# A change to a kernel

A Trainium2 kernel in raw Bass. Each change is traced through the code before it is run; then its result is given, and at the end why.

## The inputs

From the reference program:

~~~python
kernel_name = 'mk_gnn_preln_d2_gnn_r8_d3d61d'
~~~

The reference program's inputs, by name, type and shape:

~~~text
x: float32 [1250, 1024]
src: int32 [20000]
dst: int32 [20000]
edge_weight: float32 [20000]
L0_gnn_wenc: float32 [500, 1024]
L0_gnn_benc: float32 [500]
L0_gnn_wdec: float32 [1024, 500]
L0_gnn_bdec: float32 [1024]
L0_gnn_conv_weight: float32 [500, 500]
L0_gnn_lin_weight: float32 [500, 500]
L1_gnn_W: float32 [1024, 1024]
L1_gnn_b: float32 [1024]
~~~

## The kernel

This version passes the check below. Parts that the changes do not touch are left out, as marked.

~~~python
import itertools
from contextlib import ExitStack
import concourse.bass as bass
from concourse import mybir
ALU = mybir.AluOpType
ACT = mybir.ActivationFunctionType
AX = mybir.AxisListType.X
F32 = mybir.dt.float32
F32R = mybir.dt.float32r
F16 = mybir.dt.float16
BF16 = mybir.dt.bfloat16
I32 = mybir.dt.int32
U32 = mybir.dt.uint32
NODES, D, F, EDGES = 1250, 1024, 500, 20000
P = 128
T = 10
KD = D // P
KF = 4
FP = KF * P
B = 2 * P
NB = 5
S = 500
NS = 3
W = 25
NW = NODES // W
WS = S // W
WC = W * T
SUB = 5
SD = W // SUB
KC = SD * T
ROWS = NODES // SD
EP = 125
RG = ROWS // EP
ALIGN = 16
ROW = 128
HC = EDGES // ALIGN // EP
CH = EDGES // EP
RING = 3
UNITS = 4
STG = 4
XBANKS = 6
LATE = 2
XRING = 6
WPARTS = 3
LAG = 2
SIGS = 4
FIRST = 6
AHEAD = 2
OPEN = 4.0
PAIR = 2
HSCALE = 1024.0
MAGIC = 12582912.0
EPS = 1e-5
KEY, SLO, W1, W2, W3 = range(5)
QS = ((0, 4), (4, 8), (8, 10))
HK = KD // 2
LEFTS = 4
ZCOLS = 2 * P * NB
PRODUCTS = (
    ((0, 1), (1, 0), 0, (0, 0)),
    ((0, 0), (0, 0), 1, (0, 0)),
    ((0, 0), None, 1, (1, 0)),
    ((1, 0), (0, 0), 1, (1, 1)),
    ((0, 1), (1, 1), 1, (0, 1)),
    ((0, 0), (0, 1), 2, (1, 1)),
    ((1, 1), (1, 0), 2, (1, 0)),
)
NP = len(PRODUCTS)
FINAL = {out: p for p, (_, _, _, out) in enumerate(PRODUCTS)}
CHAIN = {p: max([q for q in range(p) if PRODUCTS[q][2] == PRODUCTS[p][2]], default=None) for p in range(NP)}
LEFT_SUMS = {2: ((0, 0), (1, 0), (0, 0)), 4: ((0, 1), (0, 1), (0, 0)), 5: ((0, 0), (1, 1), (0, 0))}
RIGHT_SUMS = (
    ((0, 0), (0, 1), (0, 0), -1, 0),
    ((0, 1), (1, 1), (0, 1), -1, 0),
    (None, (1, 1), (0, 0), -1, 1),
    ((1, 0), (1, 0), (1, 1), -1, 2),
    ((1, 0), (1, 0), (0, 0), 1, 5),
)
def tile_rows(t):
    return min(P, NODES - P * t)
def feat_rows(f):
    return min(P, F - P * f)
def block_cols(b):
    return min(B, NODES - B * b)
def agg_cols(n):
    return min(S, NODES - S * n)
def schedule():
    def turn(b):
        return [("t", b, q) for q in range(KD // 2)]
    def statistics(b):
        return [("stats", 2 * b), ("stats", 2 * b + 1), ("var", 2 * b, 2 * b + 2), ("scale", 2 * b, 2 * b + 2)]
    def norms(b):
        return [("norm", 2 * b), ("norm", 2 * b + 1)]
    def encoder(b):
        return [("e", b, f) for f in range(KF)]
    def mix(*lists):
        return [s for _, _, s in sorted(((j + 0.5) / len(l), i, s) for i, l in enumerate(lists) for j, s in enumerate(l))]
    cut_we = [("cut", "we", k) for k in range(KD)]
# ... lines 99 to 103 left out
    steps = statistics(0)[:3] + [("starts",), ("idents",)] + statistics(0)[3:] + norms(0) + statistics(1)[:3] + cut_we[:1]
# ... lines 105 to 119 left out
    def due(w):
        return w + OPEN * (NW - w) / NW
# ... lines 122 to 166 left out
                steps += [("cut", "wd", k // 2)]
        if n + 1 < NS:
            steps += [("raw", n + 1)]
        steps += [("s", n)]
    assert not turned
    for t in range(T):
        steps += [("p", t), ("stats1", t), ("roots1", t), ("norm1", t)]
        if t:
            steps += [("h1lo", t - 1)]
    steps += [("h1lo", T - 1), ("load", "w1", 1)]
    steps += [("layer1",), ("bias",)]
    shares = [("share", t) for t in range(T)]
    products = [(p, b) for p in range(NP) for b in range(NB)]
    for b in range(NB):
        for f in range(KD):
            steps += [("z", b, f)]
            if b < 3 and f % 2:
                steps += shares[:1]
                shares = shares[1:]
            if b in (1, 2) and f >= KD - HK:
                steps += [("right", b - 1, f - KD + HK)]
        steps += [("fold", b)]
        if b >= NB - LEFTS + 1:
            steps += [("left", *products[b - NB + LEFTS - 1])]
    steps += [("load", "w1", 0)]
    for i, (p, b) in enumerate(products):
        steps += [("sum", *s) for s in products[i + LEFTS:i + LEFTS + 1] if s[0] in LEFT_SUMS]
        steps += [("left", *s) for s in products[i + LEFTS - 1:i + LEFTS]]
        if b < HK:
            steps += [("mix", j, b) for j, m in enumerate(RIGHT_SUMS) if m[4] == p]
            if 1 < p + 1 < NP and p:
                steps += [("right", p + 1, b)]
        steps += [("o", p, b)]
    return steps
def build(nc, x, edge_rows, heads_dst, nat_src, nat_dst, nat_w,
          wenc, benc, wdec, wconv, wlin, w1, b1, out):
    adj = nc.dram_tensor("adj_scratch", (P, NW, WC), F32).ap()
    rest = nc.dram_tensor("rest_scratch", (P, T, NODES), F16).ap()
    STEPS = schedule()
    banks_of, before_in_bank, accs, frees, his, last, turns = {}, {}, {}, {}, {}, {}, {}
    def bank_for(g, first, n):
        i = turns.get((first, n), 0)
        turns[first, n] = i + 1
        banks_of[g] = first + i % n
        before_in_bank[g] = last.get(banks_of[g])
        last[banks_of[g]] = g
    dense = (0, XBANKS)
    for s in STEPS:
# ... lines 215 to 220 left out
        elif s[0] in ("t", "e", "g", "z", "bias", "edges"):
# ... lines 222 to 233 left out
            for g in [s] if parts is None else [(*s, i) for i in range(parts)]:
                accs[g] = len(accs)
                if s[0] != "z":
                    frees[g] = len(frees)
                if s[0] in ("t", "g", "s"):
                    his[g] = len(his)
    nth = {(p, b): p * NB + b for p in range(NP) for b in range(NB)}
    sums = {s: i + 1 for i, s in enumerate([s for s in STEPS if s[0] in ("fold", "sum")])}
    mixes = {s[1:]: i + 1 for i, s in enumerate([s for s in STEPS if s[0] == "mix"])}
    cuts = {s: i for i, s in enumerate([s for s in STEPS if s[0] == "cut"])}
    with ExitStack() as ctx:
        base = (nc.sbuf_base + 31) // 32 * 32
        def at(name, shape, dt, off):
            n = 1
            for s in shape[1:]:
                n *= s
            assert base + off + n * (2 if dt in (F16, BF16) else 4) <= nc.sbuf_usable_end, name
            return nc.alloc_sbuf_tensor_at(name, shape, dt, offset=base + off)
        def sem(name):
            return ctx.enter_context(nc.semaphore(name))
        top = [0]
        def small(name, shape, dt):
            n = 1
            for s in shape[1:]:
                n *= s
            off = top[0]
            top[0] += (n * (2 if dt in (F16, BF16) else 4) + 31) // 32 * 32
            return at(name, shape, dt, off)
# ... lines 262 to 297 left out
        R_HT = (top[0] + 31) // 32 * 32
        R_C = R_HT + 40000
        R_H0T = R_HT + 4 * KD * ZCOLS + 4 * 8192 + 1024
        R_STG = R_H0T + 32768
        R_RAW = R_STG + 4000 + SIGS * B * 4
        R_G = R_RAW + 20000
        R_OX = R_G + 40960
        R_X = R_OX + (RING * SUB * (256 + 8 * KC) + 31) // 32 * 32
        R_END = R_X + 4 * 4096
# ... lines 307 to 322 left out
        before = at("before", [EP, HC, ROWS], F16, R_C)
# ... lines 324 to 336 left out
        wd = [at("wd_hi", [P, KF, D], F32R, R_C + 16384), at("wd_lo", [P, KF, D], F32R, R_C)]
        x1_at = [4096 * i for i in range(4)] + [R_RAW - R_H0T + 3616 + 4096 * i for i in range(4)] + [R_RAW - R_H0T - 480, 16384]
        x1 = [at(f"x1_{t}", [P, D], F32, R_H0T + o) for t, o in enumerate(x1_at)]
        relu1 = at("relu1", [P, 2, D], F32, R_H0T + 20480)
        b1_bc = at("b1_bc", [P, D], F32, R_H0T + 29696)
        bt = at("bt", [P, D], F32, R_H0T + 33792)
        assert R_H0T + 58368 <= R_G
        h1 = [at("h1_hi", [P, T, D], F16, R_G), at("h1_lo", [P, T, D], F16, R_G + 20480)]
        zs = at("zs", [P, KD, ZCOLS], F32, R_HT)
        quarter = {h: at(f"w1_{h[0]}{h[1]}", [P, HK, D // 2], F32, R_G + 16384 * h[0] + 8192 * h[1]) for h in itertools.product(range(2), range(2))}
        right_at = R_HT + 4 * KD * ZCOLS
        right = [[at(f"right{i}{j}", [P, HK, D // 2], F32R, right_at + 16384 * i + 8192 * j) for j in range(2)] for i in range(2)]
        right_whole = [at(f"right_whole{i}", [P, HK, D // 2], F32, right_at + 16384 * i + 8192) for i in range(2)]
        left_at = R_H0T + 20480
        left = [at(f"left{j}", [P, LEFTS, HK, P], F32R, left_at + 2048 * LEFTS * j) for j in range(2)]
        assert right_at + 32768 <= R_H0T and left_at + 4096 * LEFTS <= R_RAW - 480
        cut_of = {
            "we": (at("we_raw", [P, KD, F], F32, R_G + 16000), we),
            "wc": (at("wc_raw", [P, KF, F], F32, R_X + 8000), wc),
            "wl": (at("wl_raw", [P, KF, F], F32, R_H0T + 8000), wl),
            "wd": (at("wd_raw", [P, KF, D], F32, R_C), wd),
        }
        bank = [ctx.enter_context(nc.psum_tensor(f"bank{i}", [128, 512], F32)) for i in range(8)]
        wbank = bank[XBANKS:]
        heads_in = sem("heads_in")
        before_ready = sem("before_ready")
        rows_in = sem("rows_in")
        benc_in = sem("benc_in")
        b1_in = sem("b1_in")
        x_in = [sem(f"x_in{t}") for t in range(T)]
        cut_in = {n: sem(f"{n}_in") for n in ("wc", "wl", "wd")}
        we_in = [sem(f"we_in{i}") for i in range(2)]
        w1_in = {h: sem(f"w1_in{h[0]}{h[1]}") for h in quarter}
        first_in = [sem(f"first_in{i}") for i in range(2)]
        zs_ready = sem("zs_ready")
        pad_ready = sem("pad_ready")
        summed = sem("summed")
        left_hi = sem("left_hi")
        left_ready = sem("left_ready")
        mixed = sem("mixed")
        right_hi = sem("right_hi")
        right_ready = sem("right_ready")
        raw_in = [sem(f"raw_in{n}") for n in range(NS)]
# ... lines 380 to 435 left out
        block = ctx.enter_context(nc.Block())
        def acc_done(eng, g):
            eng.wait_ge(acc_ready, accs[g] + 1)
        def hi_done(eng, g):
            eng.wait_ge(hi_ready, his[g] + 1)
        def read_done(eng, g):
            if g[0] == "z":
                eng.wait_ge(zs_ready, KD * g[1] + g[2] + 1)
            else:
                eng.wait_ge(bank_free, frees[g] + 1)
        def cut_done(eng, name, k):
            eng.wait_ge(cut_ready[name], k + 1)
        def cut_lo(eng, ops, s):
            raw_w, parts = cut_of[s[1]]
            eng.wait_ge(cut_hi, cuts[s] + 1)
            ops.tensor_tensor(parts[1][:, s[2], :], raw_w[:, s[2], :], parts[0][:, s[2], :].bitcast(F32),
                              ALU.subtract).then_inc(cut_ready[s[1]], 1)
        def loaded(eng, name, k):
            eng.wait_ge(we_in[k * 2 // KD] if name == "we" else cut_in[name], 16)
        def side(b, place):
            t, h = place
            return zs[:, HK * h:HK * (h + 1), P * (2 * b + t):P * (2 * b + t + 1)]
        def right_side(p):
            h = PRODUCTS[p][1]
            return right_whole[p % 2] if p < 2 or h is None else quarter[h]
        def left_free(eng, p, b):
            i = nth[p, b] - LEFTS
            if i >= 0:
                acc_done(eng, ("o", i // NB, i % NB))
        def right_free(eng, p):
            if p >= 2:
                acc_done(eng, ("o", p - 2, NB - 1))
        @block.sync
        def _(sp):
            def rows(a, t):
                return a[P * t:P * t + tile_rows(t), :]
            def load_raw(n, done):
                sp.dma_start(raw[:, 0:agg_cols(n) // W, :, :].rearrange("p w s d -> p w (s d)"),
                             adj[:, WS * n:WS * n + agg_cols(n) // W, :]).then_inc(done, 16)
            sp.dma_start(heads_i[:], heads_dst).then_inc(heads_in, 16)
            for t in range(XRING):
# ... lines 477 to 482 left out
            for s in STEPS:
# ... lines 484 to 487 left out
                elif s[0] == "general":
                    for i in range(STG):
                        sp.wait_ge(stage_out[i], 16 * len(range(i, NW, STG)))
                    sp.wait_ge(missed_ready, 1)
                    m = sp.value_load(missed[0:1, 0:1], min_val=0, max_val=1)
# ... lines 493 to 505 left out
                elif s == ("load", "wc"):
                    acc_done(sp, ("t", NB - 1, KD // 2 - 1))
                    sp.dma_start(cut_of["wc"][0][:], wconv.rearrange("(k p) f -> p k f", p=P)).then_inc(cut_in["wc"], 16)
                elif s == ("load", "wl"):
                    acc_done(sp, ("e", NB - 1, KF - 1))
                    sp.dma_start(cut_of["wl"][0][:], wlin.rearrange("(k p) f -> p k f", p=P)).then_inc(cut_in["wl"], 16)
                elif s[:2] == ("load", "w1"):
                    def fourth(h):
                        return w1[512 * h[0]:512 * (h[0] + 1), 512 * h[1]:512 * (h[1] + 1)].rearrange("(k p) f -> p k f", p=P)
                    if s[2]:
                        acc_done(sp, ("p", T - 1, 1))
                        for i in range(2):
                            sp.dma_start(right_whole[i][:], fourth(PRODUCTS[i][1])).then_inc(first_in[i], 16)
                    else:
                        acc_done(sp, ("z", NB - 1, KD - 1))
                        for h in ((0, 0), (0, 1), (1, 1), (1, 0)):
                            sp.dma_start(quarter[h][:], fourth(h)).then_inc(w1_in[h], 16)
                elif s[0] == "raw":
                    n = s[1]
                    if n:
                        sp.wait_ge(unit_ready, T * n)
                    else:
                        for i in range(STG):
                            sp.wait_ge(stage_out[i], 16 * len(range(i, WS, STG)))
                    load_raw(n, raw_in[n])
                elif s == ("load", "wd"):
# ... lines 532 to 543 left out
                elif s[0] == "layer1":
                    read_done(sp, ("p", T - 1, 1))
                    m = sp.value_load(missed[0:1, 0:1], min_val=0, max_val=1)
                    with sp.If(m != 0):
# ... lines 548 to 552 left out
                        acc_done(sp, ("bias",))
                        for b in range(NB):
                            if b:
                                acc_done(sp, ("z", b - 1, KD - 1))
                            sp.dma_start(a2_rest[:, :, 0:block_cols(b)], rest[:, :, B * b:B * b + block_cols(b)]).then_inc(rest_in, 16)
                            sp.wait_ge(rest_in, 16 * (NB + b + 1))
                    sp.wait_ge(stage_ready, NW)
                elif s[0] == "o":
                    p, b = s[1:]
                    t, i = PRODUCTS[p][3]
                    if FINAL[t, i] == p:
                        half = slice(512 * i, 512 * (i + 1))
                        read_done(sp, s)
                        sp.dma_start(rows(out, 2 * b + t)[:, half], x1[2 * b + t][0:tile_rows(2 * b + t), half]).then_inc(out_done, 16)
            sp.wait_ge(out_done, 16 * 2 * T)
        @block.gpsimd
        def _(pool):
            def iota(o, pattern, first, step):
                nc.gpsimd.iota(o, pattern, base=first, channel_multiplier=step,
                               allow_small_or_imprecise_dtypes=True).then_inc(iotas, 1)
            iota(lane[:], [[1, 128]], 0, 0)
            iota(pcol[:], [[0, 1]], 0, 1)
            iota(firsts[:], [[SD, ROWS]], 0, 0)
            nc.gpsimd.memset(mv[:], 1.0).then_inc(iotas, 1)
            iota(wbase[:], [[-SD * EP, RG]], 0, -SD)
            iota(iota_s[:], [[1, 128]], 0, 0)
            iota(iota_k[:], [[1, WC]], 1, 0)
            nc.gpsimd.memset(epsc[:], EPS).then_inc(iotas, 1)
            nc.gpsimd.memset(ones[:], 1.0).then_inc(iotas, 1)
            nc.gpsimd.memset(ones16[:], 1.0).then_inc(iotas, 1)
            nc.gpsimd.memset(minus_half[:], -0.5).then_inc(iotas, 1)
            pool.wait_ge(iotas, 11)
            nc.gpsimd.memset(hT[0][96:128, KF - 1, :].bitcast(F32), 1.0).then_inc(bias_rows, 1)
            nc.gpsimd.memset(hT[1][96:128, KF - 1, :].bitcast(F32), 0.0).then_inc(bias_rows, 1)
            pool.wait_ge(bias_rows, 2)
            for s in STEPS:
                if s[0] == "starts":
                    pool.wait_ge(starts_ready, 1)
                    for j in range(RG):
                        nc.gpsimd.indirect_dma_start(edges[:, j, :, :].rearrange("p f e -> p (f e)"), None, edge_rows,
                                                     bass.IndirectOffsetOnAxis(ap=start[:, j:j + 1], axis=0)).then_inc(rows_in, 16)
                elif s[0] == "var":
                    t0, t1 = s[1:]
                    pool.wait_ge(var_ready, t0 // 2 + 1)
                    nc.gpsimd.tensor_tensor(std[:, t0:t1], dis[:, t0:t1], minus_half[:, 0:t1 - t0], ALU.pow).then_inc(power_ready, 1)
                elif s[0] == "general":
                    pool.wait_ge(missed_ready, 1)
                    m = pool.value_load(missed[0:1, 0:1], min_val=0, max_val=1)
                    with pool.If(m != 0):
                        pool.wait_ge(stage_ready, NW)
                        nc.gpsimd.memset(dacc[:], 0.0).then_inc(gen_deg, 1)
                        with pool.Fori(0, NW) as w:
                            pool.wait_ge(gen_deg, w + 1)
                            pool.wait_ge(gen_stage, 3 * w + 3)
                            nc.gpsimd.tensor_tensor(dacc[:], dacc[:], stage[:, 1, :], ALU.add).then_inc(gen_deg, 1)
                        pool.wait_ge(gen_deg, NW + 1)
                    pool.wait_ge(stage_ready, NW)
                elif s == ("load", "w1", 1):
                    acc_done(pool, ("p", T - 1, 1))
                    nc.gpsimd.memset(zs[:, :, NODES:ZCOLS], 0.0).then_inc(pad_ready, 1)
                elif s[0] == "share":
                    t = s[1]
                    n = tile_rows(t)
                    pool.wait_ge(bt_ready, t + 1)
                    pool.wait_ge(h1_ready, T)
                    nc.gpsimd.tensor_tensor(x1[t][0:n, :], x1[t][0:n, :], bt[0:n, :], ALU.add).then_inc(xo_ready, 1)
        @block.scalar
        def _(act):
            act.wait_ge(iotas, 11)
            nc.scalar.activation(csum[:, 0:1], epsc[:], ACT.Sigmoid)
            for s in STEPS:
# ... lines 624 to 637 left out
                elif s[0] == "cut":
                    raw_w, parts = cut_of[s[1]]
                    loaded(act, s[1], s[2])
                    nc.scalar.copy(parts[0][:, s[2], :], raw_w[:, s[2], :]).then_inc(cut_hi, 1)
                elif s[0] == "t":
                    b, q = s[1:]
# ... lines 644 to 662 left out
                elif s[0] == "g":
                    t = s[1]
                    n = tile_rows(t)
                    acc_done(act, s)
                    nc.scalar.copy(g_[0][0:n, t, :], bank[banks_of[s]][0:n, 0:F]).then_inc(hi_ready, 1)
                elif s[0] == "parts":
                    act.wait_ge(rows_in, 16 * RG)
# ... lines 670 to 672 left out
                    nc.scalar.copy(df, edges[:, :, 1, :])
                    nc.scalar.copy(sf, edges[:, :, 0, :]).then_inc(parts_ready, 1)
                elif s[0] == "edges":
                    act.wait_ge(cap_acc, 1)
# ... lines 677 to 679 left out
                elif s[0] == "win":
                    w = s[1]
                    act.wait_ge(pair_used, w + 1)
                    o = wbank[w % 2][:, 0:2 * WC].rearrange("p (i c s d) -> p c i s d", i=SUB, c=2, s=T)
                    nc.scalar.copy(cnt[:, :, W * w:W * w + W].rearrange("p s (i d) -> p i s d", i=SUB), o[:, 0]).then_inc(cnt_ready, 1)
                    if w >= STG:
                        act.wait_ge(stage_out[w % STG], 16 * (w // STG))
                    nc.scalar.copy(stage[:, w % STG, :].rearrange("p (s i d) -> p i s d", s=T, i=SUB), o[:, 1]).then_inc(stage_ready, 1)
                elif s[0] == "general":
                    act.wait_ge(missed_ready, 1)
                    m = act.value_load(missed[0:1, 0:1], min_val=0, max_val=1)
                    with act.If(m != 0):
                        for i in range(STG):
                            act.wait_ge(stage_out[i], 16 * len(range(i, NW, STG)))
                        act.wait_ge(stage_ready, NW)
                        with act.Fori(0, NW) as w:
                            act.wait_ge(gen_used, CH * w + CH + 1)
                            act.wait_ge(gen_deg, w + 1)
                            nc.scalar.copy(stage[:, 0, :], wbank[0][:, WC:2 * WC]).then_inc(gen_stage, 1)
                            nc.scalar.copy(cnt[:, :, bass.ds(w * W, W)],
                                           wbank[0][:, 0:WC].rearrange("p (s d) -> p s d", d=W)).then_inc(gen_stage, 1)
                            nc.scalar.copy(stage[:, 1, :], wbank[0][:, 0:WC]).then_inc(gen_stage, 1)
                            act.wait_ge(gen_stage, 3 * w + 3)
                            act.dma_start(adj[:, bass.ds(w, 1), :], stage[:, 0:1, :]).then_inc(gen_out, 16)
# ... lines 704 to 722 left out
                elif s[0] == "s":
                    n = s[1]
                    c = agg_cols(n)
                    for f in range(KF):
                        g = ("s", n, f)
                        acc_done(act, g)
                        nc.scalar.copy(st[0][0:feat_rows(f), f, S * n:S * n + c], bank[banks_of[g]][0:feat_rows(f), 0:c]).then_inc(hi_ready, 1)
                elif s[0] == "norm1":
                    t = s[1]
# ... lines 732 to 739 left out
                elif s[0] == "z":
                    b, f = s[1:]
                    n = block_cols(b)
                    acc_done(act, s)
                    nc.scalar.copy(zs[:, f, B * b:B * b + n], bank[banks_of[s]][:, 0:n]).then_inc(zs_ready, 1)
                elif s[0] == "left":
                    p, b = s[1:]
                    left_free(act, p, b)
                    if p == 3:
                        act.wait_ge(summed, sums["fold", b])
                    elif p in LEFT_SUMS:
                        act.wait_ge(summed, sums["sum", p, b])
                    else:
                        act.wait_ge(zs_ready, KD * (b + 1))
                    if b == NB - 1:
                        act.wait_ge(pad_ready, 1)
                    nc.scalar.copy(left[0][:, nth[p, b] % LEFTS, :, :], side(b, PRODUCTS[p][0])).then_inc(left_hi, 1)
                elif s[0] == "right":
                    p, k = s[1:]
                    right_free(act, p)
                    if p < 2:
                        act.wait_ge(first_in[p], 16)
                    else:
                        n = max([mixes[j, k] for j, m in enumerate(RIGHT_SUMS) if m[4] < p])
                        act.wait_ge(mixed, n)
                        act.wait_ge(w1_in[1, 1], 16)
                    nc.scalar.copy(right[p % 2][0][:, k, :], right_side(p)[:, k, :]).then_inc(right_hi, 1)
                elif s[0] == "share":
                    t = s[1]
                    n = tile_rows(t)
                    act.wait_ge(cb_ready, 1)
                    act.wait_ge(b1_in, 16)
                    if t >= 1:
                        act.wait_ge(xo_ready, t)
                    nc.scalar.activation(bt[0:n, :], b1_bc[0:n, :], ACT.Copy, scale=cb[0:n, t:t + 1]).then_inc(bt_ready, 1)
        @block.vector
        def _(dve):
            chain = [0]
            v = nc.vector
            def link(ins):
                chain[0] += 1
                ins.then_inc(vec, 1)
                dve.wait_ge(vec, chain[0])
            def divide(o, tmp, a, n):
                link(v.tensor_scalar(tmp, a, 1.0 / n, -(n - 1) / (2.0 * n), ALU.mult, ALU.add))
                link(v.tensor_scalar(o, tmp, MAGIC, MAGIC, ALU.add, ALU.subtract))
            def statistics(t, src, n, rows):
                for i in range(2):
                    if n > 1 and i == 0:
                        dve.wait_ge(mv_ready, n - 1)
                    ins = v.bn_stats(stats[0:rows, t % 2, i, :], src[:, 512 * i:512 * (i + 1)])
                link(ins)
                v.bn_aggr(mv[0:rows, t, :], stats[0:rows, t % 2, :, :].rearrange("p a b -> p (a b)")).then_inc(mv_ready, 1)
            def norm1(t):
                n = tile_rows(t)
                dve.wait_ge(mv_ready, T + t + 1)
                dve.wait_ge(std_ready, t + 1)
                r, m = rstd[0:n, t:t + 1], nbias[0:n, t:t + 1]
                link(v.reciprocal(r, std[0:n, t:t + 1]))
                link(v.tensor_tensor(r, r, dis_s[0:n, t:t + 1], ALU.mult))
                v.scalar_tensor_tensor(m, mv[0:n, t, 0:1], -1.0, r, ALU.mult, ALU.mult).then_inc(rstd_ready, 1)
# ... lines 801 to 808 left out
            for s in STEPS:
# ... lines 810 to 876 left out
                elif s[:2] == ("lo", "t"):
# ... lines 878 to 881 left out
                    v.tensor_tensor(h0T[b % 2][1][:, 2 * q:2 * q + 2, 0:n],
                                    bank[banks_of[s]][:, 0:2 * B].rearrange("p (k n) -> p k n", k=2)[:, :, 0:n],
                                    h0T[b % 2][0][:, 2 * q:2 * q + 2, 0:n].bitcast(F32), ALU.subtract).then_inc(bank_free, 1)
                elif s[:2] == ("lo", "e"):
                    b, f = s[2:]
                    m, n = feat_rows(f), block_cols(b)
                    dve.wait_ge(sig_ready, b * KF + f + 1)
                    v.tensor_tensor(hT[1][0:m, f, B * b:B * b + n], sig[0:m, (b * KF + f) % SIGS, 0:n],
                                    hT[0][0:m, f, B * b:B * b + n].bitcast(F32), ALU.subtract).then_inc(bank_free, 1)
                elif s[:2] == ("lo", "g"):
                    s = s[1:]
# ... lines 893 to 897 left out
                elif s[0] == "general":
                    dve.wait_ge(missed_ready, 1)
                    m = dve.value_load(missed[0:1, 0:1], min_val=0, max_val=1)
                    with dve.If(m != 0):
# ... lines 902 to 904 left out
                        def glink(ins):
                            n[0] += 1
                            ins.then_inc(gen_fields, 1)
                            dve.wait_ge(gen_fields, n[0])
# ... lines 909 to 922 left out
                        def keyed(m_, rel, hi_, width):
                            v.tensor_scalar(a, rel, 0.0, None, ALU.is_ge).then_inc(gen_fields, 1)
                            dve.wait_ge(gen_fields, m_ + 1)
                            v.scalar_tensor_tensor(a, rel, float(width), a, ALU.is_lt, ALU.mult).then_inc(gen_fields, 1)
                            dve.wait_ge(gen_fields, m_ + 2)
                            v.scalar_tensor_tensor(d_, hi_, float(width), rel, ALU.mult, ALU.add).then_inc(gen_fields, 1)
                            dve.wait_ge(gen_fields, m_ + 3)
                            v.scalar_tensor_tensor(key, d_, 1.0, a, ALU.add, ALU.mult).then_inc(gen_fields, 1)
# ... lines 931 to 947 left out
                        dve.wait_ge(gen_fields, n1 + 1)
                        v.tensor_scalar(shi, a, MAGIC, MAGIC, ALU.add, ALU.subtract).then_inc(gen_fields, 1)
                        dve.wait_ge(gen_fields, n1 + 2)
                        v.scalar_tensor_tensor(slo, shi, -float(P), df, ALU.mult, ALU.add).then_inc(gen_fields, 1)
# ... lines 952 to 954 left out
                        with dve.Fori(0, NW) as w:
# ... lines 956 to 967 left out
                            dve.wait_ge(gen_rest, w * 2 + 1)
                            v.tensor_tensor(rest16[1][:], wbank[0][:, 0:WC], rest16[0][:], ALU.subtract).then_inc(gen_rest, 1)
                            dve.wait_ge(gen_out, w * 16 + NW * 16 + 16)
                        dve.wait_ge(gen_used, 2 * NW * CH + 1)
                    dve.wait_ge(missed_ready, 1)
                elif s[0] == "unit":
# ... lines 974 to 977 left out
                    v.tensor_tensor(units[1][:, u % UNITS, 0:c].rearrange("p (w d) -> p w d", d=W), raw[:, 0:c // W, k, :],
                                    units[0][:, u % UNITS, 0:c].bitcast(F32).rearrange("p (w d) -> p w d", d=W),
                                    ALU.subtract).then_inc(unit_ready, 1)
                elif s[0] == "s":
                    n = s[1]
                    c = agg_cols(n)
                    for f in range(KF):
# ... lines 985 to 987 left out
                        v.tensor_tensor(st[1][0:m, f, S * n:S * n + c], bank[banks_of[g]][0:m, 0:c],
                                        st[0][0:m, f, S * n:S * n + c].bitcast(F32), ALU.subtract).then_inc(bank_free, 1)
                elif s[0] == "degree":
                    k = s[1]
                    dve.wait_ge(cnt_ready, NW)
                    v.tensor_reduce(deg[:, k:k + 1], cnt[:, k, :], AX, ALU.add).then_inc(deg_parts, 1)
                elif s[0] == "degrees":
# ... lines 995 to 1005 left out
                    link(v.tensor_copy(dis16[:, :, 0], dis_s[:]))
                    v.tensor_tensor(dis16[:, :, 1], dis_s[:], dis16[:, :, 0], ALU.subtract).then_inc(dis_ready, 1)
                    dve.wait_ge(dis_ready, 1)
                elif s[0] == "c":
# ... lines 1010 to 1029 left out
                elif s[0] == "h1lo":
# ... lines 1031 to 1033 left out
                    dve.wait_ge(h1_hi_ready, t + 1)
                    v.tensor_tensor(h1[1][0:n, t, :], relu1[0:n, t % 2, :], h1[0][0:n, t, :], ALU.subtract).then_inc(h1_ready, 1)
                elif s[0] == "bias":
                    acc_done(dve, s)
# ... lines 1038 to 1041 left out
                elif s[0] == "fold":
                    b = s[1]
                    dve.wait_ge(zs_ready, KD * (b + 1))
                    if b == NB - 1:
                        dve.wait_ge(pad_ready, 1)
                    v.tensor_tensor(side(b, (1, 0)), side(b, (1, 0)), side(b, (1, 1)), ALU.add).then_inc(summed, 1)
                elif s[0] == "sum":
                    p, b = s[1:]
                    place, one, other = LEFT_SUMS[p]
                    dve.wait_ge(summed, sums[s] - 1)
                    v.tensor_tensor(side(b, place), side(b, one), side(b, other), ALU.subtract).then_inc(summed, 1)
                elif s[0] == "mix":
                    j, k = s[1:]
                    place, one, other, sign, beside = RIGHT_SUMS[j]
                    for h in (one, other):
                        dve.wait_ge(w1_in[h], 16)
                    if place is None:
                        right_free(dve, beside + 1)
                    if mixes[j, k] > 1:
                        dve.wait_ge(mixed, mixes[j, k] - 1)
                    into = right_whole[(beside + 1) % 2] if place is None else quarter[place]
                    v.tensor_tensor(into[:, k, :], quarter[one][:, k, :], quarter[other][:, k, :],
                                    ALU.add if sign > 0 else ALU.subtract).then_inc(mixed, 1)
                elif s[0] == "left":
                    p, b = s[1:]
                    slot = nth[p, b] % LEFTS
                    dve.wait_ge(xo_ready, T)
                    dve.wait_ge(left_hi, nth[p, b] + 1)
                    v.tensor_tensor(left[1][:, slot, :, :], side(b, PRODUCTS[p][0]), left[0][:, slot, :, :].bitcast(F32),
                                    ALU.subtract).then_inc(left_ready, 1)
                elif s[0] == "right":
                    p, k = s[1:]
                    dve.wait_ge(right_hi, HK * p + k + 1)
                    v.tensor_tensor(right[p % 2][1][:, k, :], right_side(p)[:, k, :], right[p % 2][0][:, k, :].bitcast(F32),
                                    ALU.subtract).then_inc(right_ready, 1)
                elif s[0] == "o":
                    p, b = s[1:]
                    t, i = PRODUCTS[p][3]
                    t += 2 * b
                    n = tile_rows(t)
                    acc_done(dve, s)
                    if p:
                        read_done(dve, ("o", p - 1, b))
                    dve.wait_ge(xo_ready, t + 1)
                    xs = x1[t][0:n, 512 * i:512 * (i + 1)]
                    v.scalar_tensor_tensor(xs, bank[banks_of[s]][0:n, :], dis_u[0:n, t:t + 1], xs, ALU.mult, ALU.add).then_inc(bank_free, 1)
        @block.tensor
        def _(pe):
            def take(g):
                if before_in_bank[g] is not None:
                    read_done(pe, before_in_bank[g])
                elif banks_of[g] >= XBANKS:
                    pe.wait_ge(stage_ready, NW)
                return bank[banks_of[g]]
            def product(o, lhs, rhs, first, last):
                pe.matmul(o, lhs[0], rhs[0], start=first, stop=False, skip_group_check=True)
                pe.matmul(o, lhs[0], rhs[1], start=False, stop=False, skip_group_check=True)
                return pe.matmul(o, lhs[1], rhs[0], start=False, stop=last, skip_group_check=True)
            def layer1_z(o, b, f, tiles, parts):
                c = block_cols(b)
                for k in tiles:
# ... lines 1103 to 1105 left out
                    for part in parts:
                        if part:
                            pe.wait_ge(rest_in, 16 * (NB + b + 1))
                        moving = a2_rest[0:n, k, 0:c] if part else a2[0:n, k, B * b:B * b + c]
                        for i in range(2):
# ... lines 1111 to 1115 left out
            def layer1(parts):
                for s in STEPS[STEPS.index(("layer1",)) + 1:]:
# ... lines 1118 to 1151 left out
                    elif s[0] == "o":
                        p, b = s[1:]
                        slot = nth[p, b] % LEFTS
                        if CHAIN[p] is None:
                            o = take(s)
                        else:
                            o = bank[banks_of[s]]
                            read_done(pe, ("o", CHAIN[p], b))
                        pe.wait_ge(left_ready, nth[p, b] + 1)
                        for k in range(HK):
                            pe.wait_ge(right_ready, HK * p + k + 1)
                            ins = product(o[:], [left[j][:, slot, k, :] for j in range(2)], [right[p % 2][j][:, k, :] for j in range(2)],
                                          CHAIN[p] is None and k == 0, k == HK - 1)
                        ins.then_inc(acc_ready, 1)
            pe.wait_ge(iotas, 11)
            pe.wait_ge(before_ready, 1)
            for j in range(RG):
                for c in range(HC):
                    ins = pe.matmul(wbank[1][0:EP, 2 * ROWS + 2 + j:2 * ROWS + 3 + j], before[:, c, EP * j:EP * (j + 1)], ones16[0:EP, :],
                                    start=(j == 0 and c == 0), stop=(c == HC - 1), skip_group_check=True)
            ins.then_inc(starts_acc, 1)
            for s in STEPS:
# ... lines 1174 to 1239 left out
                elif s[0] == "general":
                    pe.wait_ge(missed_ready, 1)
                    m = pe.value_load(missed[0:1, 0:1], min_val=0, max_val=1)
                    with pe.If(m != 0):
                        def pair(k, first):
                            pe.wait_ge(gen_pair, k + 1)
                            key, o = gen_key[:], wbank[0]
                            pe.matmul(o[:, 0:WC], gen_src[0][:], key, start=first, stop=False, skip_group_check=True)
                            for part in gen_src[1:]:
                                ins = pe.matmul(o[:, WC:2 * WC], part[:], key, start=False, stop=False, skip_group_check=True)
                            ins.then_inc(gen_used, 1)
                        def counted(k, first):
                            pe.wait_ge(gen_pair, k + NW * CH + 1)
                            pe.matmul(wbank[0][:, 0:WC], gen_src[0][:], gen_key[:], start=first, stop=False,
                                      skip_group_check=True).then_inc(gen_used, 1)
# ... lines 1255 to 1325 left out
def kernel(**inputs):
# ... lines 1327 to 1330 left out
    def rows(v, pad):
        v = np.concatenate([v, np.full(ROW + ALIGN, pad, v.dtype)]).view(np.int32)
        return np.lib.stride_tricks.sliding_window_view(v, ROW)[0:EDGES + ALIGN:ALIGN]
    def natural(v):
        return np.ascontiguousarray(v.reshape(EP, CH))
    def padded(v):
        return np.ascontiguousarray(np.concatenate([v, np.zeros((FP - len(v), *v.shape[1:]), v.dtype)]))
# ... lines 1338 to 1349 left out
    args = [nc.dram_tensor(n, v.shape, mybir.dt.from_np(v.dtype), kind="ExternalInput").ap() for n, v in arrays.items()]
    out = nc.dram_tensor("out", (NODES, D), F32, kind="ExternalOutput").ap()
# ... lines 1352 to 1355 left out
~~~

## The check

Each version is built for the chip and then run in the instruction-level simulator with its race detector on. The run must end, and the outputs must be finite and agree with the reference within bounds. A version can fail by a data race, a semaphore race, a deadlock, NaN or inf, wrong values, a read of memory that it has not written, or a refusal by the build. The simulator fills memory that was never written with NaN and refuses most reads of bytes that still belong to an earlier tile.

## Change 1, to the kernel above

~~~diff
--- before.py
+++ after.py
@@ -57,25 +57,29 @@
 LEFTS = 4
 ZCOLS = 2 * P * NB
 PRODUCTS = (
-    ((0, 1), (1, 0), 0, (0, 0)),
-    ((0, 0), (0, 0), 1, (0, 0)),
-    ((0, 0), None, 1, (1, 0)),
-    ((1, 0), (0, 0), 1, (1, 1)),
-    ((0, 1), (1, 1), 1, (0, 1)),
-    ((0, 0), (0, 1), 2, (1, 1)),
-    ((1, 1), (1, 0), 2, (1, 0)),
+    ((0, 1), 0, (0, 0)),
+    ((0, 0), 1, (0, 0)),
+    ((0, 0), 1, (1, 0)),
+    ((1, 0), 1, (1, 1)),
+    ((0, 1), 1, (0, 1)),
+    ((0, 0), 2, (1, 1)),
+    ((1, 1), 2, (1, 0)),
 )
 NP = len(PRODUCTS)
-FINAL = {out: p for p, (_, _, _, out) in enumerate(PRODUCTS)}
-CHAIN = {p: max([q for q in range(p) if PRODUCTS[q][2] == PRODUCTS[p][2]], default=None) for p in range(NP)}
+FINAL = {out: p for p, (_, _, out) in enumerate(PRODUCTS)}
+CHAIN = {p: max([q for q in range(p) if PRODUCTS[q][1] == PRODUCTS[p][1]], default=None) for p in range(NP)}
 LEFT_SUMS = {2: ((0, 0), (1, 0), (0, 0)), 4: ((0, 1), (0, 1), (0, 0)), 5: ((0, 0), (1, 1), (0, 0))}
-RIGHT_SUMS = (
-    ((0, 0), (0, 1), (0, 0), -1, 0),
-    ((0, 1), (1, 1), (0, 1), -1, 0),
-    (None, (1, 1), (0, 0), -1, 1),
-    ((1, 0), (1, 0), (1, 1), -1, 2),
-    ((1, 0), (1, 0), (0, 0), 1, 5),
+RIGHTS = (
+    (3, (0, 1), (0, 0)),
+    (2, (1, 1), "before"),
+    (6, (1, 0), "before"),
+    (5, (1, 1), (0, 1)),
+    (4, (1, 1), None),
+    (0, (1, 0), None),
+    (1, (0, 0), None),
 )
+NK = len(RIGHTS) - 2
+RIGHT_AT = ((3, 4), (4, 12), (12, 14), (20, 21), (22, 23), (28, 29), (32, 33))
 def tile_rows(t):
     return min(P, NODES - P * t)
 def feat_rows(f):
@@ -173,7 +177,7 @@
         steps += [("p", t), ("stats1", t), ("roots1", t), ("norm1", t)]
         if t:
             steps += [("h1lo", t - 1)]
-    steps += [("h1lo", T - 1), ("load", "w1", 1)]
+    steps += [("h1lo", T - 1), ("load", "w1")]
     steps += [("layer1",), ("bias",)]
     shares = [("share", t) for t in range(T)]
     products = [(p, b) for p in range(NP) for b in range(NB)]
@@ -183,25 +187,28 @@
             if b < 3 and f % 2:
                 steps += shares[:1]
                 shares = shares[1:]
-            if b in (1, 2) and f >= KD - HK:
-                steps += [("right", b - 1, f - KD + HK)]
+            here = KD * b + f
+            for i, (_, _, minus) in enumerate(RIGHTS):
+                if minus and RIGHT_AT[i][0] == here:
+                    steps += [("mix", i, k) for k in range(HK)]
+            for i in range(len(RIGHTS)):
+                if RIGHT_AT[i][1] == here:
+                    steps += [("right", i, k) for k in range(HK)] + [("send", i)]
         steps += [("fold", b)]
         if b >= NB - LEFTS + 1:
             steps += [("left", *products[b - NB + LEFTS - 1])]
-    steps += [("load", "w1", 0)]
     for i, (p, b) in enumerate(products):
         steps += [("sum", *s) for s in products[i + LEFTS:i + LEFTS + 1] if s[0] in LEFT_SUMS]
         steps += [("left", *s) for s in products[i + LEFTS - 1:i + LEFTS]]
-        if b < HK:
-            steps += [("mix", j, b) for j, m in enumerate(RIGHT_SUMS) if m[4] == p]
-            if 1 < p + 1 < NP and p:
-                steps += [("right", p + 1, b)]
         steps += [("o", p, b)]
+        if b == NB - 1 and p + 2 < NP:
+            steps += [("fetch", p + 2)]
     return steps
 def build(nc, x, edge_rows, heads_dst, nat_src, nat_dst, nat_w,
           wenc, benc, wdec, wconv, wlin, w1, b1, out):
     adj = nc.dram_tensor("adj_scratch", (P, NW, WC), F32).ap()
     rest = nc.dram_tensor("rest_scratch", (P, T, NODES), F16).ap()
+    kept = nc.dram_tensor("right_scratch", (NK, P, 2, HK, D // 2), F32).ap()
     STEPS = schedule()
     banks_of, before_in_bank, accs, frees, his, last, turns = {}, {}, {}, {}, {}, {}, {}
     def bank_for(g, first, n):
@@ -240,6 +247,7 @@
     nth = {(p, b): p * NB + b for p in range(NP) for b in range(NB)}
     sums = {s: i + 1 for i, s in enumerate([s for s in STEPS if s[0] in ("fold", "sum")])}
     mixes = {s[1:]: i + 1 for i, s in enumerate([s for s in STEPS if s[0] == "mix"])}
+    made = {p: i for i, (p, _, _) in enumerate(RIGHTS)}
     cuts = {s: i for i, s in enumerate([s for s in STEPS if s[0] == "cut"])}
     with ExitStack() as ctx:
         base = (nc.sbuf_base + 31) // 32 * 32
@@ -343,10 +351,11 @@
         assert R_H0T + 58368 <= R_G
         h1 = [at("h1_hi", [P, T, D], F16, R_G), at("h1_lo", [P, T, D], F16, R_G + 20480)]
         zs = at("zs", [P, KD, ZCOLS], F32, R_HT)
-        quarter = {h: at(f"w1_{h[0]}{h[1]}", [P, HK, D // 2], F32, R_G + 16384 * h[0] + 8192 * h[1]) for h in itertools.product(range(2), range(2))}
         right_at = R_HT + 4 * KD * ZCOLS
-        right = [[at(f"right{i}{j}", [P, HK, D // 2], F32R, right_at + 16384 * i + 8192 * j) for j in range(2)] for i in range(2)]
-        right_whole = [at(f"right_whole{i}", [P, HK, D // 2], F32, right_at + 16384 * i + 8192) for i in range(2)]
+        both = [at(f"right{i}", [P, 2, HK, D // 2], F32R, right_at + 16384 * i) for i in range(2)]
+        right = [[both[i][:, j, :, :] for j in range(2)] for i in range(2)]
+        second, whole = [[at(f"{n}{i}", [P, HK, D // 2], F32, right_at + 16384 * i + 8192 * j) for i in range(2)]
+                        for j, n in enumerate(("second", "whole"))]
         left_at = R_H0T + 20480
         left = [at(f"left{j}", [P, LEFTS, HK, P], F32R, left_at + 2048 * LEFTS * j) for j in range(2)]
         assert right_at + 32768 <= R_H0T and left_at + 4096 * LEFTS <= R_RAW - 480
@@ -366,8 +375,9 @@
         x_in = [sem(f"x_in{t}") for t in range(T)]
         cut_in = {n: sem(f"{n}_in") for n in ("wc", "wl", "wd")}
         we_in = [sem(f"we_in{i}") for i in range(2)]
-        w1_in = {h: sem(f"w1_in{h[0]}{h[1]}") for h in quarter}
-        first_in = [sem(f"first_in{i}") for i in range(2)]
+        w1_in = [sem(f"w1_in{i}") for i in range(len(RIGHTS))]
+        kept_out = [sem(f"kept_out{i}") for i in range(NK)]
+        kept_in = {p: sem(f"kept_in{p}") for p in range(2, NP)}
         zs_ready = sem("zs_ready")
         pad_ready = sem("pad_ready")
         summed = sem("summed")
@@ -455,16 +465,12 @@
         def side(b, place):
             t, h = place
             return zs[:, HK * h:HK * (h + 1), P * (2 * b + t):P * (2 * b + t + 1)]
-        def right_side(p):
-            h = PRODUCTS[p][1]
-            return right_whole[p % 2] if p < 2 or h is None else quarter[h]
+        def slot_of(i):
+            return (i + 1) % 2
         def left_free(eng, p, b):
             i = nth[p, b] - LEFTS
             if i >= 0:
                 acc_done(eng, ("o", i // NB, i % NB))
-        def right_free(eng, p):
-            if p >= 2:
-                acc_done(eng, ("o", p - 2, NB - 1))
         @block.sync
         def _(sp):
             def rows(a, t):
@@ -512,14 +518,24 @@
                 elif s[:2] == ("load", "w1"):
                     def fourth(h):
                         return w1[512 * h[0]:512 * (h[0] + 1), 512 * h[1]:512 * (h[1] + 1)].rearrange("(k p) f -> p k f", p=P)
-                    if s[2]:
-                        acc_done(sp, ("p", T - 1, 1))
-                        for i in range(2):
-                            sp.dma_start(right_whole[i][:], fourth(PRODUCTS[i][1])).then_inc(first_in[i], 16)
-                    else:
-                        acc_done(sp, ("z", NB - 1, KD - 1))
-                        for h in ((0, 0), (0, 1), (1, 1), (1, 0)):
-                            sp.dma_start(quarter[h][:], fourth(h)).then_inc(w1_in[h], 16)
+                    def bring(i):
+                        _, first, minus = RIGHTS[i]
+                        sp.dma_start(whole[slot_of(i)][:], fourth(first)).then_inc(w1_in[i], 16)
+                        if minus and minus != "before":
+                            sp.dma_start(second[slot_of(i)][:], fourth(minus)).then_inc(w1_in[i], 16)
+                    acc_done(sp, ("p", T - 1, 1))
+                    for i in range(2):
+                        bring(i)
+                elif s[0] == "send" and s[1] < NK:
+                    i = s[1]
+                    sp.wait_ge(right_ready, HK * (i + 1))
+                    sp.dma_start(kept[i], both[slot_of(i)][:].bitcast(F32)).then_inc(kept_out[i], 16)
+                    sp.wait_ge(kept_out[i], 16)
+                    bring(i + 2)
+                elif s[0] == "fetch":
+                    p = s[1]
+                    acc_done(sp, ("o", p - 2, NB - 1))
+                    sp.dma_start(both[p % 2][:].bitcast(F32), kept[made[p]]).then_inc(kept_in[p], 16)
                 elif s[0] == "raw":
                     n = s[1]
                     if n:
@@ -559,7 +575,7 @@
                     sp.wait_ge(stage_ready, NW)
                 elif s[0] == "o":
                     p, b = s[1:]
-                    t, i = PRODUCTS[p][3]
+                    t, i = PRODUCTS[p][2]
                     if FINAL[t, i] == p:
                         half = slice(512 * i, 512 * (i + 1))
                         read_done(sp, s)
@@ -755,15 +771,12 @@
                         act.wait_ge(pad_ready, 1)
                     nc.scalar.copy(left[0][:, nth[p, b] % LEFTS, :, :], side(b, PRODUCTS[p][0])).then_inc(left_hi, 1)
                 elif s[0] == "right":
-                    p, k = s[1:]
-                    right_free(act, p)
-                    if p < 2:
-                        act.wait_ge(first_in[p], 16)
+                    i, k = s[1:]
+                    if (i, k) in mixes:
+                        act.wait_ge(mixed, mixes[i, k])
                     else:
-                        n = max([mixes[j, k] for j, m in enumerate(RIGHT_SUMS) if m[4] < p])
-                        act.wait_ge(mixed, n)
-                        act.wait_ge(w1_in[1, 1], 16)
-                    nc.scalar.copy(right[p % 2][0][:, k, :], right_side(p)[:, k, :]).then_inc(right_hi, 1)
+                        act.wait_ge(w1_in[i], 16)
+                    nc.scalar.copy(right[slot_of(i)][0][:, k, :], whole[slot_of(i)][:, k, :]).then_inc(right_hi, 1)
                 elif s[0] == "share":
                     t = s[1]
                     n = tile_rows(t)
@@ -1051,17 +1064,17 @@
                     dve.wait_ge(summed, sums[s] - 1)
                     v.tensor_tensor(side(b, place), side(b, one), side(b, other), ALU.subtract).then_inc(summed, 1)
                 elif s[0] == "mix":
-                    j, k = s[1:]
-                    place, one, other, sign, beside = RIGHT_SUMS[j]
-                    for h in (one, other):
-                        dve.wait_ge(w1_in[h], 16)
-                    if place is None:
-                        right_free(dve, beside + 1)
-                    if mixes[j, k] > 1:
-                        dve.wait_ge(mixed, mixes[j, k] - 1)
-                    into = right_whole[(beside + 1) % 2] if place is None else quarter[place]
-                    v.tensor_tensor(into[:, k, :], quarter[one][:, k, :], quarter[other][:, k, :],
-                                    ALU.add if sign > 0 else ALU.subtract).then_inc(mixed, 1)
+                    i, k = s[1:]
+                    if RIGHTS[i][2] == "before":
+                        dve.wait_ge(w1_in[i], 16)
+                        if (i - 1, k) in mixes:
+                            dve.wait_ge(mixed, mixes[i - 1, k])
+                        minus = whole[slot_of(i - 1)]
+                    else:
+                        dve.wait_ge(w1_in[i], 32)
+                        minus = second[slot_of(i)]
+                    v.tensor_tensor(whole[slot_of(i)][:, k, :], whole[slot_of(i)][:, k, :], minus[:, k, :],
+                                    ALU.subtract).then_inc(mixed, 1)
                 elif s[0] == "left":
                     p, b = s[1:]
                     slot = nth[p, b] % LEFTS
@@ -1070,13 +1083,15 @@
                     v.tensor_tensor(left[1][:, slot, :, :], side(b, PRODUCTS[p][0]), left[0][:, slot, :, :].bitcast(F32),
                                     ALU.subtract).then_inc(left_ready, 1)
                 elif s[0] == "right":
-                    p, k = s[1:]
-                    dve.wait_ge(right_hi, HK * p + k + 1)
-                    v.tensor_tensor(right[p % 2][1][:, k, :], right_side(p)[:, k, :], right[p % 2][0][:, k, :].bitcast(F32),
-                                    ALU.subtract).then_inc(right_ready, 1)
+                    i, k = s[1:]
+                    dve.wait_ge(right_hi, HK * i + k + 1)
+                    if i + 1 < len(RIGHTS) and RIGHTS[i + 1][2] == "before":
+                        dve.wait_ge(mixed, mixes[i + 1, k])
+                    v.tensor_tensor(right[slot_of(i)][1][:, k, :], whole[slot_of(i)][:, k, :],
+                                    right[slot_of(i)][0][:, k, :].bitcast(F32), ALU.subtract).then_inc(right_ready, 1)
                 elif s[0] == "o":
                     p, b = s[1:]
-                    t, i = PRODUCTS[p][3]
+                    t, i = PRODUCTS[p][2]
                     t += 2 * b
                     n = tile_rows(t)
                     acc_done(dve, s)
@@ -1158,8 +1173,11 @@
                             o = bank[banks_of[s]]
                             read_done(pe, ("o", CHAIN[p], b))
                         pe.wait_ge(left_ready, nth[p, b] + 1)
+                        if p < 2:
+                            pe.wait_ge(right_ready, HK * (made[p] + 1))
+                        else:
+                            pe.wait_ge(kept_in[p], 16)
                         for k in range(HK):
-                            pe.wait_ge(right_ready, HK * p + k + 1)
                             ins = product(o[:], [left[j][:, slot, k, :] for j in range(2)], [right[p % 2][j][:, k, :] for j in range(2)],
                                           CHAIN[p] is None and k == 0, k == HK - 1)
                         ins.then_inc(acc_ready, 1)
~~~

### Trace

1. Hunks in order, without judgement.
 - PRODUCTS loses its right operand. FINAL, CHAIN and later `PRODUCTS[p][2]` are reindexed. RIGHTS (7 entries), NK = 5 and RIGHT_AT replace RIGHT_SUMS.
 - Schedule: step `("load", "w1", 1)` becomes `("load", "w1")`, and `("load", "w1", 0)` goes. "mix", "right" and "send" move into the z loop; "fetch" follows block 4 of each product up to p = 4.
 - DRAM scratch `kept` (5, P, 2, 4, 512) and map `made` are added.
 - SBUF: quarter goes. `both`, `second` and `whole` occupy the right region.
 - Semaphores: w1_in list of 7, kept_out (5), kept_in (p = 2..6). first_in goes.
 - right_side and right_free go; slot_of comes.
 - sync: bring, send, fetch. scalar: "right". vector: "mix", "right". tensor: "o" waits.

2. Are the seven right operands algebraically the old ones? The old code makes quarter00 = W01-W00, quarter01 = W11-W01, product 2 = W11-quarter00, and product 6 = (W10-W11)+quarter00. New values: i=0 gives W01-W00 for p=3; i=1 gives W11-(W01-W00) for p=2; i=2 gives W10-(W11-W01+W00) for p=6; i=3 gives W11-W01 for p=5. i=4, 5, 6 give W11, W10, W00 for p=4, 0, 1. All seven match. LEFT_SUMS and the output and chain columns are unchanged, and the index shift 3→2, 2→1 is applied in FINAL, CHAIN, sync "o" and vector "o".

3. Layout. `both[i]` takes 2*4*512*4 = 16384 bytes at right_at + 16384*i. Its part 0 is `second`, its part 1 is `whole` at +8192. The total is 32768 bytes, the span already asserted. The first loads wait for `acc_done(sp, ("p", T - 1, 1))`. Does second[1], newly filled this early, hit live bytes? It covers R_HT+57344..65536, inside wd_hi (R_C+16384.. = R_HT+56384..72768), whose reader is the decoder product on PE; that wait covers it as it covered right_whole before. Other aliases are partly in omitted lines.

4. Slot traffic for i=0 (slot 1). `bring(0)` puts W01 in whole[1] and W00 in second[1], two DMAs with 32 on w1_in[0]. The mix at here=3 waits `dve.wait_ge(w1_in[i], 32)`, the full count for both, so sharing the semaphore is sound. It writes whole[1], mixed = 1..4. At here=4, mix 1 comes first in the step order (mixes are appended before rights): it waits w1_in[1] ≥ 16 and mixed ≥ 1..4, reads whole[1], writes whole[0], mixed = 5..8. ACT for right 0 waits mixed ≥ 1..4 and copies whole[1][k] over second[1][k], whose only reader was mix 0 at that k. DVE right 0 waits right_hi ≥ 1..4 and mixed ≥ 5..8, then overwrites whole[1][k] in place. Both earlier readers are behind waits; no race here.

5. Slot reuse. Send 0 waits right_ready ≥ 4, stores both[1], waits kept_out[0] ≥ 16, and brings W10 into whole[1]. Mix 1's reads of whole[1] precede right_ready 4 through the mixed wait. Middle trip: at here=12, mix 2 waits w1_in[2] and mixed ≥ 5..8, reading whole[0]; right 1 then waits mixed ≥ 9..12 before overwriting whole[0]. Send 1 waits right_ready ≥ 8, stores slot 0, and brings W11 and W01 (32 on w1_in[3]). Send 2 at here=14 waits 12, send 3 at 21 waits 16, send 4 at 23 waits 20 and brings i=6 into slot 1. Each bring precedes its mix or right on the step list, so no cycle forms. The stores are waited on before the overwriting loads.

6. Last trips. i=5 has slot_of(5) = 0 and i=6 has slot 1, matching `right[p % 2]` for p=0 and p=1. Sends 5 and 6 fail `s[1] < NK` and match no printed later branch. PE for p=0 waits right_ready ≥ 4*(5+1) = 24, for p=1 waits 28, the final total. For p=2 it waits kept_in[2], whose fetch waits `acc_done(sp, ("o", 0, 4))`, so slot 0 is no longer read. p=6 is fetched after ("o", 4, 4). kept[made[p]] indexes 1, 0, 4, 3, 2, all stored. All five stores were waited on before.

7. Operand legality. `both[...][:].bitcast(F32)` with the F32 DRAM scratch is a same-dtype DMA from sync, so no cast arises. DVE tensor_tensor inputs all start at partition 0. Closed.

8. The renamed load step: which engines look for it? Sync compares `s[:2] == ("load", "w1")`, which still holds for the two-tuple. gpsimd, whose block is printed in full and untouched by any hunk, has:
 `elif s == ("load", "w1", 1):`
 `acc_done(pool, ("p", T - 1, 1))`
 `nc.gpsimd.memset(zs[:, :, NODES:ZCOLS], 0.0).then_inc(pad_ready, 1)`
 Can that test be true after the change? The schedule now appends `("load", "w1")`, a tuple of length 2, and the `("load", "w1", 0)` line is gone too. A length-2 tuple never equals a length-3 one. The memset is never issued, and pad_ready stays at 0.

9. Who waits on pad_ready? Vector, at ("fold", 4): `if b == NB - 1: dve.wait_ge(pad_ready, 1)`. Scalar, at ("left", p, 4): `act.wait_ge(pad_ready, 1)`. No other printed line increments it. The z steps of block 4 run; then DVE stops at fold 4, after zs_ready reaches 8*5 = 40. ACT continues with the lefts appended after folds and later: b ≥ 2 appends products[0], [1], [2], the next is products[3] at i=0, and at i=1 products[4] = (0, 4), where ACT stops for good.

10. How far do the rest get? With DVE held at fold 4, the DVE ("left", 0, 2) appended after fold 4 is never issued, so left_ready stays at 2. The DVE ("o", 0, 0) is not reached either. PE passes o(0,0) and o(0,1), needing left_ready 1 and 2, and waits at o(0,2) for 3. Sync waits at ("fetch", 2) for o(0,4). Four engines are then stuck, while gpsimd runs out of work after its shares.

11. Does the missing memset show otherwise first? zs columns 1250..1279 would be stale bytes or NaN, but their only readers, fold 4 and left (p,4), sit behind the waits that never pass. So the hang comes before any bad read.

12. Forecast. Steps 2 to 7 found the new right-operand traffic ordered. Steps 8 to 10 give a fault certain on every schedule: a semaphore with no producer, waited on by vector and scalar. The kernel should not end. A race through an omitted alias would be a weaker, merely possible alternative.

Verdict before the run: it deadlocks (chance of passing: 2 in 100).

### Result

The version deadlocked.

~~~text
DeadlockException: Deadlock detected!
simulate(): machine quiescent with 7 timeline(s) still parked — deadlock:
  The program has branches, so an instruction said to be still to come may never run.
  Core 0: DVE is stuck at I-2810 (TensorTensor, kernel.py:1060): pad_ready (Sem138) is 0 and must be >= 1. Nothing found on this core adds to it.
  Core 0: ACT is stuck at I-1455 (TensorCopy, kernel.py:772): pad_ready (Sem138) is 0 and must be >= 1. Nothing found on this core adds to it.
  Core 0: SP is stuck at I-425 (DMACopy, kernel.py:538): acc_ready (Sem181) is 156 and must be >= 159. PE I-8078 (Matmult, kernel.py:1114) would add 1, but comes 12 instructions after I-8066, where PE is stuck; 108 more instructions would add to it.
  Core 0: PL is stuck at I-12151 (EventSemaphore, just after kernel.py:634): barrier_Pool_Activation_PE_DVE_SP_gather (Sem96) is 0 and must be >= 4. ACT I-12142 (Drain, just after kernel.py:772) would add 1, but comes 62 instructions after I-1455, where ACT is stuck; 3 more instructions would add to it.
  Core 0: PE is stuck at I-8066 (EventSemaphore, just before kernel.py:1112): left_ready (Sem141) is 2 and must be >= 3. DVE I-2813 (TensorTensor, kernel.py:1083) would add 1, but comes 2 instructions after I-2810, where DVE is stuck; 32 more instructions would add to it.
~~~

## Trying a fix

Step 8 found this fault. DVE at fold 4 and ACT at the left of block 4 wait for `pad_ready` (0, must be 1), and nothing adds to it. The Pool test still names `("load", "w1", 1)`; it must match the shortened step `("load", "w1")`.

~~~diff
--- before.py
+++ after.py
@@ -624,5 +624,5 @@
                         pool.wait_ge(gen_deg, NW + 1)
                     pool.wait_ge(stage_ready, NW)
-                elif s == ("load", "w1", 1):
+                elif s == ("load", "w1"):
                     acc_done(pool, ("p", T - 1, 1))
                     nc.gpsimd.memset(zs[:, :, NODES:ZCOLS], 0.0).then_inc(pad_ready, 1)
~~~

The step occurs once, so the memset is issued once and `pad_ready` reaches 1, behind the same wait for `("p", T - 1, 1)` as in the passing kernel. DVE can then finish fold 4, and PE, ACT and SP follow. The fetches and the products from p = 2 onward run for the first time and could show a second fault, but their waits on `acc_done`, `kept_out` and `kept_in` look complete, so success is likely. Chance of passing: 91 in 100.

The patched version passed the check.

The run passes, which confirms that the lost Pool step was the fault and that the later fetches and products complete; the patched version was not run on a chip. The patch cures the fault: it restores the zeroing as well as the increment, brings back only the wait for `("p", T - 1, 1)` that stood before it in the passing kernel, and gives nothing up. The printed code shows no other test that still names the old three-part step.

## Why change 1 failed

The rule comes from the code: a wait for 1 on a semaphore that nothing increments never passes, and an exact `==` between tuples of different lengths is never true. Before the change, the schedule's `("load", "w1", 1)` equalled the Pool test, so the zeroing and its increment were issued. A chip would be harmed too: the Trainium skill on debugging hangs lists an unsatisfiable semaphore wait as a cause of kernel hangs.

The trace in hindsight. The forecast was right, and steps 8 and 9 decided it, with step 10 placing the stops of PE and SP where the run found them.

Step 11 is false in "their only readers, fold 4 and left (p,4)". The sums (2, 4) and (5, 4) also read those columns, through `side(4, (1, 0))` and `side(4, (1, 1))`. They wait on `summed`, which fold 4 must first raise, so the hang still comes first.

Step 3, on the decoder's reader of `wd_hi` and on aliases, rested partly on left-out lines, and it passes over `cut_lo`, which is written to read each high part in order to form the low one. The pass of the patched version settles in the simulator the doubts over slot reuse, `kept` and `second`, since the patch leaves those lines alone.

To carry over. When a change renames or shortens a schedule step that several engine blocks match, compare every block's test with the new tuple, exact `==` tests above all, and confirm that each semaphore still waited on keeps a producer.
